# Rework of the edge phase's PSUM layout (logits, softmax and sum banks), and of when its gathers, one-hot tiles and pending groups are issued

A Trainium2 kernel in Tile, reviewed for correctness before it was run.

## The reference

~~~python
import numpy as np
import jax
import jax.numpy as jnp
def _softmax(x, axis=-1):
    return jax.nn.softmax(x, axis=axis)
def _gelu(x):
    return jax.nn.gelu(x, approximate=True)
def _silu(x):
    return jax.nn.silu(x)
def _sigmoid(x):
    return jax.nn.sigmoid(x)
def _layernorm(x, axis=-1, eps=1e-05):
    m = jnp.mean(x, axis=axis, keepdims=True)
    v = jnp.var(x, axis=axis, keepdims=True)
    return (x - m) / jnp.sqrt(v + eps)
def _scatter_add(tgt, idx, src, axis=0):
    return tgt.at[idx].add(src)
def _segment_sum(src, seg, n):
    return jax.ops.segment_sum(src, seg, n)
kernel_name = 'mk_gnn_preln_d1_gnn_r8_851e41'
def setup_inputs(seed: int=0):
    np.random.seed(seed)
    _w = jnp.asarray
    def _rec_inputs():
        import jax
        import jax.numpy as jnp
        _gk = jax.random.key(seed)
        x = -0.000202 + 1 * jax.random.normal(jax.random.fold_in(_gk, 1), (12500, 128), jnp.float32)
        src = jax.random.randint(jax.random.fold_in(_gk, 2), (200000,), 0, 12500, jnp.int32)
        dst = jnp.minimum((12500 * jax.random.uniform(jax.random.fold_in(_gk, 3), (200000,)) ** 2.0).astype(jnp.int32), 99999)
        _o = jnp.argsort(dst, stable=True)
        src = src[_o]
        dst = dst[_o]
        edge_attr_64 = 0.000155561 + 1.00019 * jax.random.normal(jax.random.fold_in(_gk, 11), (200000, 64), jnp.float32)
        return (x, src, dst, edge_attr_64)
    x, src, dst, edge_attr_64 = _rec_inputs()
    def _L0_gnn_setup():
        import jax, jax.numpy as jnp
        import numpy as np
        N_NODES, N_EDGES = (6250, 75000)
        NODE_DIM, EDGE_DIM = (128, 64)
        H, HD = (4, 32)
        key = jax.random.key(seed)
        k = jax.random.split(key, 6)
        node_features = jax.random.normal(k[0], (N_NODES, NODE_DIM), jnp.float32)
        edge_indices = jax.random.randint(k[1], (2, N_EDGES), 0, N_NODES, jnp.int32)
        edge_features = jax.random.normal(k[2], (N_EDGES, EDGE_DIM), jnp.float32)
        W_node = jax.random.normal(k[3], (H * HD, NODE_DIM), jnp.float32) / np.sqrt(NODE_DIM).astype(np.float32)
        W_edge = jax.random.normal(k[4], (H * HD, EDGE_DIM), jnp.float32) / np.sqrt(EDGE_DIM).astype(np.float32)
        a = jax.random.normal(k[5], (H, 3 * HD), jnp.float32)
        return {'node_features': node_features, 'edge_indices': edge_indices, 'edge_features': edge_features, 'W_node': W_node, 'W_edge': W_edge, 'a': a}
    _L0_gnn_all = _L0_gnn_setup()
    _L0_gnn_in = {k: v for k, v in _L0_gnn_all.items() if k in ('W_node', 'W_edge', 'a')}
    del _L0_gnn_all
    return {'x': x, 'src': src, 'dst': dst, 'edge_attr_64': edge_attr_64, 'L0_gnn_W_node': _L0_gnn_in['W_node'], 'L0_gnn_W_edge': _L0_gnn_in['W_edge'], 'L0_gnn_a': _L0_gnn_in['a']}
def reference(x, src, dst, edge_attr_64, L0_gnn_W_node, L0_gnn_W_edge, L0_gnn_a):
    import jax
    import jax.numpy as jnp
    def _L0_gnn_ref(node_features, edge_indices, edge_features, W_node, W_edge, a):
        import jax, jax.numpy as jnp
        import numpy as np
        N_NODES, N_EDGES = (6250, 75000)
        NODE_DIM, EDGE_DIM = (128, 64)
        H, HD = (4, 32)
        num_nodes = node_features.shape[0]
        num_edges = edge_indices.shape[1]
        h = (node_features @ W_node.T).reshape(num_nodes, H, HD)
        e = (edge_features @ W_edge.T).reshape(num_edges, H, HD)
        src, tgt = (edge_indices[0], edge_indices[1])
        h_src = h[src]
        h_tgt = h[tgt]
        att_in = jnp.concatenate([h_src, h_tgt, e], axis=-1)
        att = jnp.sum(att_in * a, axis=-1)
        att = jnp.where(att > 0, att, 0.2 * att)
        m = jnp.maximum(jax.ops.segment_max(att, tgt, num_segments=num_nodes), 0.0)
        ex = jnp.exp(att - m[tgt])
        ones = jnp.ones((num_edges,), node_features.dtype)
        deg = jax.ops.segment_sum(ones, tgt, num_segments=num_nodes)
        denom = jax.ops.segment_sum(ex, tgt, num_segments=num_nodes) + (num_edges - deg)[:, None] * jnp.exp(-m)
        w = ex / denom[tgt]
        h_prime = jax.ops.segment_sum(w[:, :, None] * h_src, tgt, num_segments=num_nodes)
        return h_prime.reshape(num_nodes, H * HD)
    edge_index = jnp.stack([src, dst])
    h = jnp.maximum(_layernorm(x, axis=-1), 0.0)
    x = x + _L0_gnn_ref(h, edge_index, edge_attr_64, L0_gnn_W_node, L0_gnn_W_edge, L0_gnn_a)
    return x
_drawn_inputs = setup_inputs
def setup_inputs(seed=0):
    import zlib
    import numpy as np
    out = dict(_drawn_inputs(seed))
    spreads = {}
    factors = {}
    for name, (base, spread) in spreads.items():
        noise = np.random.default_rng([zlib.crc32(name.encode()), seed]).standard_normal(out[name].shape)
        drawn = base * np.exp(spread * noise) if base else spread * noise
        out[name] = jnp.asarray(drawn.astype(out[name].dtype))
    for name, factor in factors.items():
        out[name] = (out[name] * factor).astype(out[name].dtype)
    return out
~~~

## The kernel before

This version deadlocked:

~~~text
DeadlockException: Deadlock detected!
Tile hot_20370 (needed by I-20372, InstTensorScalarPtr from kernel.py::582) is waiting for a slot of tag 'hot' (without tag= or offset=, a tile's tag is its name) of pool 'work' (bufs=3); all of that tag's slots are held by hot_20240, hot_20339, hot_20352.
If the tiles on a line above must be live at the same time, raise bufs= for their tag or give some of them another tag.
  line 906, in kernel: with _tile.TileContext(nc) as tc:
~~~

Parts that the change does not touch are left out, as marked.

~~~python
from contextlib import ExitStack
import concourse.bass as bass
import concourse.tile as tile
from concourse import mybir
from concourse.masks import make_identity
from concourse._compat import with_exitstack
F32 = mybir.dt.float32
BF16 = mybir.dt.bfloat16
I32 = mybir.dt.int32
AF = mybir.ActivationFunctionType
OP = mybir.AluOpType
AX = mybir.AxisListType
P = 128
H, HD = 4, 32
HW = HD + 1
D = H * HD
EPS = 1e-5
SLOPE = 0.2
LN2 = 0.6931471805599453
R_CNT, R_SRC, ROW = H * HW, H * HW + 1, H * HW + 5
J = 4
GE = J * P
NE = GE - 1
WIN = 96
SPAN = 92
QG = 4
SBG = 16
PIECES = 3
SIDE = PIECES * H
NODE_T = 9
AT_ONCE = 4
RAW, MORE = 4, 2
QUADS = 8
SETS = max(NODE_T, QG * J)
PAD = 1 << 20
# ... lines 36 to 56 left out
):
    nc = tc.nc
    NP = x.shape[0]
    G = dst_rows.shape[0]
    NT = NP // P
    assert NT * P == NP >= N + WIN and x.shape[1] == D == P
    consts = ctx.enter_context(tc.tile_pool(name="consts", bufs=1))
    dram = ctx.enter_context(tc.tile_pool(name="dram", bufs=1, space=bass.MemoryType.DRAM))
    table = dram.tile([NP, ROW], F32, name="table")
    side = dram.tile([NP, SIDE], BF16, name="side")
    ident = consts.tile([P, P], F32, name="ident")
    make_identity(nc, ident)
    eps = consts.tile([P, 1], F32, name="eps")
    nc.vector.memset(eps, EPS)
    part = consts.tile([P, 1], F32, name="part")
    nc.gpsimd.iota(part, pattern=[[0, 1]], base=0, channel_multiplier=1,
                   allow_small_or_imprecise_dtypes=True)
    lane = consts.tile([P, WIN], F32, name="lane")
    nc.gpsimd.iota(lane, pattern=[[1, WIN]], base=0, channel_multiplier=0,
                   allow_small_or_imprecise_dtypes=True)
    ones = consts.tile([P, P], F32, name="ones")
    nc.vector.memset(ones, 1.0)
    srci = consts.tile([P, G, J], I32, name="srci")
    slot = consts.tile([P, G, J], F32, name="slot")
    node_at = consts.tile([P, G], F32, name="node_at")
    is_last = consts.tile([P, G, J], BF16, name="is_last")
    base_row = consts.tile([1, G], I32, name="base_row")
    base_side = consts.tile([1, G], I32, name="base_side")
    cont = consts.tile([1, G], F32, name="cont")
    thru = consts.tile([1, G], F32, name="thru")
    flag = consts.tile([1, 1], I32, name="flag")
# ... lines 88 to 93 left out
    ga_all = consts.tile([P, QUADS, QG, J, ROW], F32, name="ga")
    GA, GATHERED = {}, set()
# ... lines 96 to 114 left out
    with tc.manual_schedule():
# ... lines 116 to 125 left out
        wcat = consts.tile([P, ROW], F32, name="wcat")
        heads_of = lambda t: t[:, 0:H * HW].rearrange("p (h w) -> p h w", w=HW)
        wblk = consts.tile([P, 2 * H], F32, name="wblk")
        with tc.tile_pool(name="prep", bufs=1) as prep, tc.tile_pool(
            name="prep_ps", bufs=1, space=bass.MemoryType.PSUM
        ) as prep_ps:
            wn = prep.tile([P, D], F32, name="wn")
            nc.scalar.dma_start(wn, w_node)
            we = prep.tile([P, P], F32, name="we")
            nc.scalar.dma_start(we, w_edge2)
            ab = prep.tile([P, 3, H], F32, name="ab")
# ... lines 137 to 140 left out
            ws_ps = prep_ps.tile([P, 2, H], F32, name="ws_ps")
            nc.tensor.matmul(ws_ps, wn, ab[:, 0:2, :], start=True, stop=True)
            we_ps = prep_ps.tile([P, H], F32, name="we_ps")
# ... lines 144 to 150 left out
        def statistics(pool, rows, T):
            assert nc.vector.BN_STATS_DIM == 6
            stats = pool.tile([P, SETS, 6], F32, name="stats")
# ... lines 154 to 158 left out
            both = pool.tile([P, SETS, 2], F32, name="both")
            nc.vector.tensor_tensor(both[:, :T, :], two[:, :, 0, 1:3], two[:, :, 1, 1:3], op=OP.add)
            apart = pool.tile([P, SETS], F32, name="apart")
# ... lines 162 to 165 left out
            rstd = pool.tile([P, SETS], F32, name="rstd")
            nc.scalar.activation(rstd[:, :T], apart[:, :T], AF.Sqrt, bias=eps, scale=1 / D)
            nc.vector.reciprocal(rstd[:, :T], rstd[:, :T])
            shift = pool.tile([P, SETS], F32, name="shift")
# ... lines 170 to 178 left out
        RAWS = {}
# ... lines 180 to 193 left out
        def converted(q, psum, turn_pool, copy):
# ... lines 195 to 197 left out
            def turned_over(i):
                hT_ps = psum.tile([P, 512], F32, name="acc")
# ... lines 200 to 202 left out
                hT = turn_pool.tile([P, J, P], F32, name="hT_e", bufs=2)
# ... lines 204 to 206 left out
            for i in range(m):
# ... lines 208 to 210 left out
                for k in range(J // 2):
                    row_ps = psum.tile([P, 512], F32, name="acc")
                    row_ps = row_ps.rearrange("p (j e) -> p j e", j=2)
                    for j in range(2):
                        nc.tensor.matmul(row_ps[:, j, :ROW], made[i][:, 2 * k + j, :],
                                         wcat, start=True, stop=True)
                    nc.scalar.copy(ga[:, i, 2 * k:2 * k + 2, :], row_ps[:, :, :ROW])
            rows = ga[:, :m].rearrange("p g j r -> p (g j) r")
            nc.scalar.copy(
                rows[:, :, 0:H * HW].rearrange("p t (h w) -> p t h w", w=HW)[:, :, :, HD],
                ones[:, 0:1].unsqueeze(2).to_broadcast([P, m * J, H]))
            nc.scalar.copy(rows[:, :, R_CNT], ones[:, 0:m * J])
            yield
        stay = ctx.enter_context(tc.tile_pool(name="stay", bufs=1))
        raw_pool = ctx.enter_context(tc.tile_pool(name="raw", bufs=2))
        load = ctx.enter_context(tc.tile_pool(name="load", bufs=3))
        EA, DB, PW = {}, {}, {}
        first = stay.tile([1, G], F32, name="first")
        last = stay.tile([1, G], F32, name="last")
        def fetch_edges(q):
            g0, m = quads[q]
            ea = EA[q] = load.tile([P, QG, 2, P], F32, name="ea")
            nc.sync.dma_start(ea[:, :m], edge_t[:, g0:g0 + m])
            db = DB[q] = load.tile([WIN, QG, GE], I32, name="db", bufs=2)
            nc.sync.dma_start(db[:, :m, :], dst.rearrange("(g e) -> g e", e=GE)[g0:g0 + m]
                              .unsqueeze(0).to_broadcast([WIN, m, GE]))
        with tc.tile_pool(name="node", bufs=2) as node, tc.tile_pool(
            name="node_ps", bufs=2, space=bass.MemoryType.PSUM
        ) as node_ps, tc.tile_pool(name="index", bufs=1) as index, tc.tile_pool(
            name="index_ps", bufs=1, space=bass.MemoryType.PSUM
        ) as index_ps:
            di = index.tile([P, G, J], I32, name="di")
            ends_i = index.tile([1, 2, G], I32, name="ends_i")
# ... lines 244 to 246 left out
            def indexed():
                own = index.tile([1, G], F32, name="own")
# ... lines 249 to 262 left out
                for k, of in enumerate((first, last)):
                    w = index_ps.tile([P, G], F32, name=f"wide{k}")
                    nc.tensor.matmul(w, ones[0:1, :], of, start=True, stop=True)
                    wide_ps.append(w)
                yield
                nc.vector.tensor_scalar(node_at, wide_ps[0], part, None, op0=OP.add)
                yield
                nc.vector.tensor_tensor(slot, di, wide_ps[0].unsqueeze(2).to_broadcast([P, G, J]),
# ... lines 271 to 275 left out
                yield
                nc.vector.tensor_scalar(slot[0:1, :, 0], cont, -1.0, None, op0=OP.add)
                nc.vector.tensor_copy(is_last[0:1, :, 0], thru)
                yield
# ... lines 280 to 283 left out
            XT, HN, MV = {}, {}, {}
            tgt = node.tile([P, NT, H], F32, name="tgt", bufs=1)
            def load_nodes(b):
                if b < len(sets):
                    t0, T = sets[b]
                    XT[b] = node.tile([P, NODE_T, D], F32, name="xt", bufs=5)
# ... lines 290 to 293 left out
            def node_scaled(b):
                if b < len(sets):
                    HN[b] = node.tile([P, NODE_T, D], F32, name="hn", bufs=2)
                    yield from scaled(HN[b], XT.pop(b), sets[b][1], *MV.pop(b))
            waiting = []
            def turn_nodes(b, t1, m, row):
                hT_ps = node_ps.tile([P, 512], F32, name="hT_ps")
# ... lines 301 to 303 left out
                hT = node.tile([P, 3, P], F32, name="hT")
                nc.vector.tensor_copy(hT[:, :m, :], hT_ps[:, :m, :])
                waiting.append((b, t1, m, hT, row))
            def node_values():
                b, t1, m, hT, row = waiting.pop(0)
                row_ps = node_ps.tile([P, 512], F32, name="row_ps")
                row_ps = row_ps[:, 0:3 * 160].rearrange("p (t r) -> p t r", r=160)
                for t in range(m):
                    nc.tensor.matmul(row_ps[:, t, :ROW], hT[:, t, :], wcat, start=True, stop=True)
                nc.scalar.copy(row[:, t1:t1 + m, :], row_ps[:, :m, :ROW])
                t0, T = sets[b]
                if t1 + m < T:
                    return
                one = row[:, :T, 0:H * HW].rearrange("p t (h w) -> p t h w", w=HW)[:, :, :, HD]
                nc.vector.tensor_copy(tgt[:, t0:t0 + T, :], one)
                nc.vector.memset(one, 1.0)
                nc.vector.memset(row[:, :T, R_CNT:R_CNT + 1], 1.0)
                nc.sync.dma_start(by_tile(table, t0, T), row[:, :T, :])
            def pieces():
                tp = node.tile([P, NT, PIECES, H], BF16, name="tp", bufs=1)
                for k in range(PIECES):
                    nc.vector.tensor_copy(tp[:, :, k, :], tgt)
                    if k < PIECES - 1:
                        nc.vector.tensor_tensor(tgt, tgt, tp[:, :, k, :], op=OP.subtract)
                nc.sync.dma_start(side.rearrange("(p t) c -> p (t c)", p=P),
# ... lines 329 to 336 left out
            for b, (t0, T) in enumerate(sets):
                load_nodes(b + 4)
                if b >= len(sets) - 3 and b - len(sets) + 3 < min(2, nq):
                    fetch_edges(b - len(sets) + 3)
                row = node.tile([P, NODE_T, ROW], F32, name="row")
# ... lines 342 to 356 left out
                together(later, soon)
            assert not early
            node_values()
            pieces()
            together(index_steps)
            together(norm_raw)
    per = SBG // QG
    ends = [2, 2], [3, 3, 2, 2, 2, 2]
    amid = max(nq - sum(ends[0]) - sum(ends[1]), 0)
    supers = []
    for m in ends[0] + [n for _, n in blocks(amid, per)] + ends[1]:
        q0 = sum(supers[-1]) if supers else 0
        supers += [(q0, min(m, nq - q0))] if q0 < nq else []
    of_quad = {q: s for s, (q0, m) in enumerate(supers) for q in range(q0, q0 + m)}
    assert sorted(of_quad) == list(range(nq))
    with tc.tile_pool(name="work", bufs=2) as work, \
            tc.tile_pool(name="turned", bufs=1) as turned, \
            tc.tile_pool(name="ps", bufs=1, space=bass.MemoryType.PSUM) as ps:
        XW, LG, AT, U, DR = {}, {}, {}, {}, {}
        const_ps = ps.tile([P, WIN + G + QG * H], F32, name="const_ps")
        lane_ps, node_ps = const_ps[:, 0:WIN], const_ps[:, WIN:WIN + G]
        share_ps = const_ps[0:WIN, WIN + G:].rearrange("p (g h) -> p g h", h=H)
        nc.vector.tensor_copy(lane_ps, lane)
        nc.vector.tensor_copy(node_ps, node_at)
        tops = consts.tile([1, H, len(supers) + 1], F32, name="tops")
        nc.vector.memset(tops, 0.0)
        def groups(s):
            q0, m = supers[s]
            g0 = quads[q0][0]
            return g0, quads[q0 + m - 1][0] + quads[q0 + m - 1][1] - g0
        U8 = mybir.dt.uint8
        def windows(of, size, g, n):
            return nc.values_load_multi_w_load_instructions(
                of[0:1, g:g + n], engines=[mybir.EngineType.SP], min_val=0, max_val=(N - 1) * size,
                skip_runtime_bounds_check_because="a destination's row, and that is a node")[1]
        as_bytes = lambda d: d.bitcast(U8)
        rows_at = lambda d, at, size, rows=SPAN: as_bytes(d.rearrange("n c -> (n c)"))[
            bass.ds(at, rows * size)].rearrange("(n c) -> n c", c=size)
        moved = lambda q: WIN if q >= nq - 2 else SPAN
        def fetch_windows(q):
            g0, m = quads[q]
            pw = PW[q] = load.tile([SPAN, QG, SIDE], BF16, name="pw")
            xw = XW[q] = work.tile([WIN, QG, D], F32, name="xw", bufs=8)
# ... lines 400 to 403 left out
            for i in range(m):
                nc.sync.dma_start(as_bytes(xw[0:moved(q), i, :]), rows_at(x, at[i], 4 * D, moved(q)))
        def fetch(q):
            if q not in EA:
                fetch_edges(q)
            fetch_windows(q)
            if q not in GATHERED:
                GATHERED.add(q)
                gather(q, table, ROW, raws(q), quads[q][1])
        def fetch_rows(s):
            g0, m = groups(s)
            dr = DR[s] = turned.tile([SBG * H, NE + 2], I32, name="dr", bufs=2)
            nc.sync.dma_start(dr[0:H * m, :],
                              dst_rows[g0:g0 + m, :].unsqueeze(0).to_broadcast([H, m, NE + 2]))
        def open_logits(q):
            if q == supers[of_quad[q]][0]:
                fetch_rows(of_quad[q])
            if q + 2 < nq:
                fetch(q + 2)
            AT[q] = work.tile([SPAN, QG, GE], BF16, name="at")
            LG[q] = ps.tile([P, QG, J, PIECES, H], F32, name="lg")
        def logits(q, i):
            g0, m = quads[q]
            if i >= m:
                return
            ea, db, at, lg = EA[q], DB[q], AT[q], LG[q]
            sw = PW[q][:, i, :]
            nc.vector.tensor_tensor(
# ... lines 432 to 434 left out
            for w in range(2):
                for j in (2 * w, 2 * w + 1):
                    nc.tensor.matmul(lg[:, i, j].rearrange("p k h -> p (k h)"),
                                     at[:, i, j * P:(j + 1) * P], sw,
                                     start=i + j == 0, stop=False, skip_group_check=True)
                nc.tensor.matmul(lg[:, i, 2 * w:2 * w + 2, 0, :], ea[:, i, w, :], wblk,
                                 start=False, stop=True, skip_group_check=True)
        def add_sources(q):
            s = of_quad[q]
            g0, m = quads[q]
            s0, sm = groups(s)
            if s not in U:
                U[s] = turned.tile([P, J, SBG * H], F32, name="U", bufs=2)
            u = U[s][:, :, 0:sm * H].rearrange("p j (h g) -> p g j h", h=H)[:, g0 - s0:g0 - s0 + m]
            st = work.tile([P, QG, J, H], F32, name="st")
            nc.vector.tensor_reduce(st[:, :m], LG[q][:, :m].rearrange("p g j k h -> p g j h k"),
                                    AX.X, OP.add)
            nc.vector.tensor_tensor(u, st[:, :m], GA[q][:, :m, :, R_SRC:R_SRC + H], op=OP.add)
            for kept in (EA, DB, PW, AT, LG):
                del kept[q]
        class acc_pool:
            @staticmethod
            def tile(shape, dtype, name):
                return ps.tile(shape, dtype, name=name, bufs=3)
        XS = {}
        def run_on(n):
            unread = ps.tile([P, QG, J, PIECES, H], F32, name="lg")
            unread = unread.rearrange("p i j k h -> p (i j k h)")[:, 0:P]
            for _ in range(n):
                nc.tensor.matmul(unread, ident, ones, start=True, stop=True)
        def softmax(s):
            g0, m = groups(s)
            R = m * H
            dr = DR.pop(s)
            kp = turned.tile([SBG * H, GE + 1], F32, name="kp")
            nc.vector.tensor_tensor(kp[:R, 1:GE], dr[:R, 1:NE + 1], dr[:R, 0:NE], op=OP.is_equal)
            nc.vector.memset(kp[:R, GE:GE + 1], 0.0)
            same, same_next = kp[:R, 1:GE], kp[:R, 2:GE + 1]
            flush()
            u = U.pop(s)
            t_ps = ps.tile([SBG * H, GE], F32, name="t_ps")
            for j in range(J):
                nc.tensor.transpose(t_ps[:R, j * P:(j + 1) * P], u[:, j, :R], ident)
            low = turned.tile([P, NE], F32, name="low")
# ... lines 479 to 481 left out
            nc.vector.tensor_tensor(att, att, low[:R], op=OP.max)
            run = turned.tile([SBG * H, GE], F32, name="run")
            nc.vector.memset(run[:R, 0:1], 0.0)
            run_e = run[:R, 1:GE]
            nc.vector.tensor_tensor_scan(run_e, same, att, initial=0.0, op0=OP.mult, op1=OP.max)
            nc.scalar.copy(low[:R], att)
            ex_ps = ps.tile([P, 2 * J * SBG * H], F32, name="ex_ps", bufs=2)
            other = ex_ps[:, J * SBG * H:]
            row_ps = other[0:1, 0:R]
            nc.tensor.matmul(row_ps, run[:R, GE - 1:GE], ident[:R, :R], start=True, stop=True)
            yield
            ends = turned.tile([1, H, SBG + 1], F32, name="ends")
            nc.vector.tensor_copy(ends[:, :, 0], tops[:, :, s])
            for h in range(H):
                nc.vector.tensor_tensor_scan(ends[:, h, 1:m + 1], thru[:, g0:g0 + m],
                                             row_ps[:, h * m:(h + 1) * m], initial=tops[:, h, s:s + 1],
                                             op0=OP.mult, op1=OP.max)
            nc.vector.tensor_copy(tops[:, :, s + 1], ends[:, :, m])
            into = turned.tile([1, SBG * H], F32, name="into")
            nc.vector.tensor_tensor(into[:, :R].rearrange("o (h g) -> o h g", h=H), ends[:, :, 0:m],
                                    cont[:, g0:g0 + m].unsqueeze(1).to_broadcast([1, H, m]), op=OP.mult)
            col_ps = other[0:R, 0:1]
            nc.tensor.matmul(col_ps, into[:, :R], ones[0:1, 0:1], start=True, stop=True)
            if s == len(supers) - 1:
                run_on(8)
            yield
            col = turned.tile([SBG * H, 1], F32, name="col")
            nc.vector.tensor_copy(col[:R], col_ps)
            nc.vector.tensor_tensor_scan(att, same, att, initial=col[:R], op0=OP.mult, op1=OP.max)
            top = att
            nc.vector.tensor_tensor_scan(top[:, ::-1], same_next[:, ::-1], att[:, ::-1],
                                         initial=0.0, op0=OP.mult, op1=OP.max)
            ex = turned.tile([SBG * H, GE], F32, name="ex")
# ... lines 515 to 517 left out
            fac = turned.tile([SBG * H, 1], F32, name="fac")
# ... lines 519 to 521 left out
            diag = turned.tile([SBG * H, SBG * H], F32, name="diag")
            nc.vector.tensor_scalar(diag[:R, :R], ident[:R, :R], fac[:R], None, op0=OP.mult)
            yield
            for j in range(J):
                nc.tensor.transpose(ex_ps[:, j * SBG * H:j * SBG * H + R], ex[:R, j * P:(j + 1) * P],
                                    ident[:R, :R])
            other = acc_pool.tile([P, 512], F32, name="acc")
            fac_ps = other[:, 0:R]
            nc.tensor.matmul(fac_ps, ones[:R, :], diag[:R, :R], start=True, stop=True)
            facs = turned.tile([P, SBG * H], F32, name="facs", bufs=2)
            nc.scalar.copy(facs[:, :R], fac_ps)
            top_ps = other[:, 512 - J * SBG * H:].rearrange("p (j r) -> p j r", j=J)[:, :, 0:R]
            for j in range(J):
                nc.tensor.transpose(top_ps[:, j, :], run[:R, j * P:(j + 1) * P], ident[:R, :R])
            if s == len(supers) - 1:
                run_on(1)
            xs = turned.tile([P, J, SBG * (H + 1)], F32, name="xs", bufs=2)
            nc.vector.memset(xs[:, :, 0:m], 1.0)
            nc.scalar.copy(xs[:, :, m:m + R], top_ps)
            XS[s] = ex_ps[:, 0:J * SBG * H].rearrange("p (j r) -> p j r", j=J), xs, facs
            yield
        begun, divisions = [], []
        state = {}
        under_way = lambda q: 2 if supers[3][0] <= q < nq - 2 else 1
        def complete(left=0):
            due = list(divisions)
            divisions.clear()
            while len(begun) > left:
                complete_group(*begun.pop(0))
            for division in due:
                divide(*division)
        def complete_group(q, i, ga, hot, pt, acc, fc):
            g0, m = quads[q]
            g = g0 + i
            if g:
                before = state["before"]
                nc.vector.tensor_tensor(
                    ga[0:1, i, 0, 0:H * HW].rearrange("p (h w) -> p h w", w=HW),
                    before[:, 0:H * HW].rearrange("p (h w) -> p h w", w=HW),
                    fc.unsqueeze(2).to_broadcast([1, H, HW]), op=OP.mult)
                nc.scalar.copy(ga[0:1, i, 0, R_CNT:R_CNT + 1], before[:, R_CNT:R_CNT + 1])
            nc.tensor.matmul(acc, hot[:, i, 0, :], ga[:, i, 0, :], start=False, stop=True)
            nc.scalar.copy(pt[:, i, :], acc)
            state["before"] = pt[WIN:WIN + 1, i, :]
            parts = {nq - 1: (2, 3), nq - 2: (2,), nq - 3: (3,)}.get(q, ())
            if i + 1 in parts or i == m - 1:
                lo = max([k for k in parts if k <= i], default=0)
                den = work.tile([WIN, QG, H], F32, name="den")[0:moved(q)]
                nc.scalar.activation(den[:, lo:i + 1, :], pt[0:moved(q), lo:i + 1, R_SRC:R_SRC + H],
                                     AF.Exp, scale=-1.0)
                divisions.append((q, pt, den, lo, i + 1))
        FREE = 2
        HOT, RES = {}, {}
        def marks(q):
            g0, m = quads[q]
            hot = work.tile([P, QG, J, WIN + 1], F32, name="hot", bufs=3)
            nc.scalar.copy(hot[:, :m, :, WIN], is_last[:, g0:g0 + m, :])
            if q >= nq - FREE:
                for i in range(m):
                    for j in range(J):
                        nc.gpsimd.tensor_scalar(hot[:, i, j, 0:WIN], lane, slot[:, g0 + i, j:j + 1],
                                                None, op0=OP.is_equal)
            return hot
        def sums(q):
            g0, m = quads[q]
            s = of_quad[q]
            s0, sm = groups(s)
            ga = GA.pop(q)
            heads = lambda t: t[:, :, 0:sm * H].rearrange("p j (h g) -> p j h g", h=H)
            ex, xs, facs = XS[s]
            fc = facs[WIN:WIN + 1, 0:sm * H].rearrange("p (h g) -> p h g", h=H)
            pt = work.tile([WIN + 1, QG, ROW], F32, name="pt", bufs=3)
            hot = HOT.pop(q) if q in HOT else marks(q)
            beside = xs[:, :, 0:sm * (H + 1)].rearrange("p j (h g) -> p g j h", g=sm)
            nc.scalar.copy(ga[:, :m, :, R_CNT:R_SRC + H], beside[:, g0 - s0:g0 - s0 + m])
            def weigh(i):
                if i < m:
                    val = ga[:, i, :, 0:H * HW].rearrange("p j (h w) -> p j h w", w=HW)
                    weight = heads(ex)[:, :, :, g0 + i - s0]
                    nc.vector.tensor_tensor(
                        val, val, weight.unsqueeze(3).to_broadcast([P, J, H, HW]), op=OP.mult)
            ahead = 1 if q >= nq - 2 else 0
            for i in range(ahead):
                weigh(i)
            for i in range(m):
                g = g0 + i
                if q == nq - 1 - FREE and i == 1:
                    for k in range(FREE):
                        HOT[nq - FREE + k] = marks(nq - FREE + k)
                weigh(i + ahead)
                if q < nq - FREE:
                    nc.vector.tensor_tensor(
                        hot[:, i, :, 0:WIN], lane_ps.unsqueeze(1).to_broadcast([P, J, WIN]),
                        slot[:, g, :].unsqueeze(2).to_broadcast([P, J, WIN]), op=OP.is_equal)
                if i % 2 == 0:
                    bank = ps.tile([P, 512], F32, name="acc", bufs=3)
                acc = bank[0:WIN + 1, i % 2 * 256:i % 2 * 256 + ROW]
                for j in range(1, J):
                    nc.tensor.matmul(acc, hot[:, i, j, :], ga[:, i, j, :], start=j == 1, stop=False)
                complete(under_way(q) - 1)
                begun.append((q, i, ga, hot, pt, acc, fc[:, :, g - s0]))
                yield
        def divide(q, pt, den, lo, hi):
# ... lines 625 to 628 left out
            others = work.tile([WIN, QG], F32, name="others")[0:R]
            nc.vector.tensor_scalar(others[:, :n], pt[:, :, R_CNT], -1.0, float(E),
                                    op0=OP.mult, op1=OP.add)
            nc.vector.tensor_tensor(den, den, others[:, :n].unsqueeze(2).to_broadcast([R, n, H]),
                                    op=OP.mult)
            val = pt[:, :, 0:H * HW].rearrange("p g (h w) -> p g h w", w=HW)
            nc.vector.tensor_tensor(den, den, val[:, :, :, HD], op=OP.add)
            nc.vector.reciprocal(share_ps[0:R, :n, :], den)
            if not lo:
                RES[q] = work.tile([WIN, QG, D], F32, name="res")[0:R]
            res = RES[q][:, lo:hi]
            nc.vector.tensor_tensor(
                res[:, :n, :].rearrange("p g (h d) -> p g h d", d=HD), val[:, :, :, 0:HD],
                share_ps[0:R, :n, :].unsqueeze(3).to_broadcast([R, n, H, HD]), op=OP.mult)
            add = nc.gpsimd if q == nq - 2 or q == nq - 3 and lo else nc.vector
            add.tensor_tensor(res[:, :n, :], res[:, :n, :], xw, op=OP.add)
            at = windows(base_row, 4 * D, quads[q][0] + lo, n)
            for i in range(n):
                nc.sync.dma_start(rows_at(out, at[i], 4 * D, R), as_bytes(res[:, i, :]))
        def all_logits(q):
            flush()
            open_logits(q)
            for i in range(QG):
                logits(q, i)
                yield
            state["logits"] = q
        def flush():
            if "logits" in state:
                add_sources(state.pop("logits"))
        def late(q, copy=nc.scalar.copy):
            return [converted(q, acc_pool, work, copy)]
        def normed(q):
            return several(2, raw_statistics(raw_pool, q), raw_scaled(q))
        def checked():
            bad = turned.tile([1, 2, G], F32, name="bad")
# ... lines 664 to 674 left out
            fell = turned.tile([P, -(-G // P)], F32, name="fell")
            nc.vector.memset(fell, 0.0)
            for k, (g0, n) in enumerate(blocks(G, P)):
                rows = turned.tile([P, NE + 1], I32, name="rows")
                nc.scalar.dma_start(rows[:n], dst_rows[g0:g0 + n, 0:NE + 1])
                yield
                falls = turned.tile([P, NE], F32, name="low")
# ... lines 682 to 684 left out
            fell_ps = acc_pool.tile([P, 512], F32, name="acc")[0:1, 0:fell.shape[1]]
            nc.tensor.matmul(fell_ps, ones[:, 0:1], fell, start=True, stop=True)
            worst = turned.tile([1, 3], F32, name="worst")
# ... lines 688 to 690 left out
            yield
            nc.vector.tensor_tensor(worst[:, 2:3], worst[:, 0:1], worst[:, 1:2], op=OP.add)
            nc.vector.tensor_scalar(worst[:, 2:3], worst[:, 2:3], 0.5, None, op0=OP.is_gt)
            nc.vector.tensor_copy(flag, worst[:, 2:3])
            yield
        with tc.manual_schedule():
            for q in range(min(2, nq)):
                fetch(q)
            on_vector = nc.vector.tensor_copy
            assert supers[0] == (0, 2) and supers[1] == (2, 2)
            held = [(q, i) for q in range(raw, min(QUADS, nq)) for i in range(raws(q), quads[q][1])]
            GATHERED.update(range(raw, QUADS))
            def some(*numbers):
                for n in numbers:
                    for _ in range(min(n, len(held))):
                        held_gather(*held.pop(0), table, ROW)
                    yield
            together(some(2, 0, 1, 0, 1), *late(0, on_vector), normed(1))
            together(some(1, 0, 1, 0, 1), *late(1, on_vector), all_logits(0), normed(2))
            together(some(0, 0, 1), all_logits(1), raw_statistics(raw_pool, 3))
            check_steps = checked()
            for s, (q0, m) in enumerate(supers):
                ahead = list(range(q0 + m, sum(supers[s + 1]))) if s + 1 < len(supers) else []
                now, ahead = ahead[:1], ahead[1:]
                beside = [sums(q0 - 1)] if s not in (0, 2) else [] if s else late(2) + [raw_scaled(3)]
                beside += late(raw) if s == 1 else []
                if s == len(supers) - 1:
                    for _ in range(2):
                        next(beside[0])
                if not s:
                    beside.insert(0, some(1, 1, 1, 1, 1, len(held)))
                together(*beside, *map(all_logits, now), softmax(s))
                assert not held
                for k in range(m if s == 1 else m - 1):
                    now, ahead = ahead[:1], ahead[1:]
                    together(sums(q0 + k), *map(all_logits, now), *([] if s else [normed(raw)]))
                    if s > 4:
                        next(check_steps, None)
                if s < 2:
                    complete()
                for a in ahead:
                    together(all_logits(a))
                if not s:
                    together(*late(3))
            flush()
            together(check_steps)
            last_sums = sums(nq - 1)
            next(last_sums)
            redo = nc.values_load(flag[0:1, 0:1], min_val=0, max_val=1)
# ... lines 740 to 745 left out
def tile_any_order(ctx, tc, x, src, dst, edge_t, table, side, wblk, ident, part, out, by_tile, E):
    nc = tc.nc
    NP, EP = x.shape[0], src.shape[0]
    NT = NP // P
    pool = ctx.enter_context(tc.tile_pool(name="any", bufs=1))
    psum = ctx.enter_context(tc.tile_pool(name="any_ps", bufs=1, space=bass.MemoryType.PSUM))
    dram = ctx.enter_context(tc.tile_pool(name="any_dram", bufs=1, space=bass.MemoryType.DRAM))
    states = dram.tile([NP + P, ROW], F32, name="states")
    zero = pool.tile([P, 9, ROW], F32, name="zero")
# ... lines 755 to 758 left out
    trash = pool.tile([P, 1], F32, name="trash")
    nc.vector.tensor_scalar(trash, part, float(NP), None, op0=OP.add)
    mid = pool.tile([P, 1], F32, name="mid")
    nc.vector.memset(mid, 63.0 * LN2)
    power = pool.tile([P, 1], F32, name="power")
    nc.scalar.activation(power, part, AF.Exp, bias=mid, scale=-LN2)
    bound = pool.tile([P, 1], F32, name="bound")
# ... lines 766 to 769 left out
    with tc.For_i(0, EP // (2 * P), 1) as pair:
        eT = pool.tile([P, 1, P], F32, name="any_eT")
        nc.sync.dma_start(eT, pairs[:, bass.ds(pair, 1), :])
        lg = psum.tile([P, 2, H], F32, name="any_lg")
        nc.tensor.matmul(lg, eT[:, 0, :], wblk, start=True, stop=True)
        for c in range(2):
            si = pool.tile([P, 1], I32, name="any_si")
            di = pool.tile([P, 1], I32, name="any_di")
            nc.sync.dma_start(si, src_c[bass.ds(pair * 2 + c, 1)].rearrange("c p o -> (c p) o"))
            nc.sync.dma_start(di, dst_c[bass.ds(pair * 2 + c, 1)].rearrange("c p o -> (c p) o"))
            dfl = pool.tile([P, 1], F32, name="any_df")
            nc.vector.tensor_scalar(dfl, di, float(NP - 1), None, op0=OP.min)
            nc.vector.tensor_copy(di, dfl)
            ga = pool.tile([P, ROW], F32, name="any_ga")
            tg = pool.tile([P, SIDE], BF16, name="any_tg")
            st = pool.tile([P, ROW], F32, name="any_st")
            for o, i, ix in ((ga, table, si), (tg, side, di),
                             (st, states[0:NP], di)):
                nc.gpsimd.indirect_dma_start(
                    out=o, out_offset=None, in_=i,
                    in_offset=bass.IndirectOffsetOnAxis(ap=ix[:, 0:1], axis=0))
            dT = psum.tile([P, P], F32, name="any_dT")
            nc.tensor.transpose(dT, dfl.to_broadcast([P, P]), ident)
            same = pool.tile([P, P], F32, name="any_same")
            nc.vector.tensor_tensor(same, dT, dfl.to_broadcast([P, P]), op=OP.is_equal)
            att = pool.tile([P, H], F32, name="any_att")
            nc.vector.tensor_tensor(att, lg[:, c, :], ga[:, R_SRC:R_SRC + H], op=OP.add)
            for k in range(PIECES):
                nc.vector.tensor_tensor(att, att, tg[:, k * H:(k + 1) * H],
                                        op=OP.add)
            nc.vector.scalar_tensor_tensor(att, att, SLOPE, att, op0=OP.mult, op1=OP.max)
            aT = psum.tile([P, H, P], F32, name="any_aT")
            for h in range(H):
                nc.tensor.transpose(aT[:, h, :], att[:, h:h + 1].to_broadcast([P, P]), ident)
            masked = pool.tile([P, H, P], F32, name="any_masked")
            nc.vector.tensor_tensor(masked, aT, same.unsqueeze(1).to_broadcast([P, H, P]), op=OP.mult)
            top = pool.tile([P, H], F32, name="any_top")
            nc.vector.tensor_reduce(top, masked, AX.X, OP.max)
            old = st[:, R_SRC:R_SRC + H]
            nc.vector.tensor_tensor(top, top, old, op=OP.max)
            ex = pool.tile([P, 2, H], F32, name="any_ex")
            nc.vector.tensor_tensor(ex[:, 0, :], att, top, op=OP.subtract)
            nc.vector.tensor_tensor(ex[:, 1, :], old, top, op=OP.subtract)
            nc.scalar.activation(ex, ex, AF.Exp)
            val = ga[:, 0:H * HW].rearrange("p (h w) -> p h w", w=HW)
            nc.vector.tensor_tensor(val, val, ex[:, 0, :].unsqueeze(2).to_broadcast([P, H, HW]),
                                    op=OP.mult)
            nc.vector.tensor_copy(ga[:, R_SRC:R_SRC + 1], power)
            sums = psum.tile([P, ROW], F32, name="any_sums")
            nc.tensor.matmul(sums[:, 0:R_SRC + 1], same, ga[:, 0:R_SRC + 1], start=True, stop=True)
            acc = st[:, 0:H * HW].rearrange("p (h w) -> p h w", w=HW)
            nc.vector.tensor_tensor(acc, acc, ex[:, 1, :].unsqueeze(2).to_broadcast([P, H, HW]),
                                    op=OP.mult)
            nc.vector.tensor_tensor(st[:, 0:R_SRC], st[:, 0:R_SRC], sums[:, 0:R_SRC], op=OP.add)
            nc.vector.tensor_copy(old, top)
            late = pool.tile([P, 2], F32, name="any_late")
            nc.vector.tensor_tensor(late[:, 0:1], dfl, trash, op=OP.subtract)
            nc.vector.scalar_tensor_tensor(late[:, 1:2], sums[:, R_SRC:R_SRC + 1], bound,
                                           late[:, 0:1], op0=OP.is_lt, op1=OP.mult)
            ati = pool.tile([P, 1], I32, name="any_ati")
# ... lines 830 to 833 left out
    for t0, T in blocks(NT, 9):
        tab = pool.tile([P, 9, ROW], F32, name="any_tab")
        nc.sync.dma_start(tab[:, :T, :], by_tile(states[0:NP], t0, T))
        xt = pool.tile([P, 9, D], F32, name="any_xt")
        nc.sync.dma_start(xt[:, :T, :], by_tile(x, t0, T))
        others = pool.tile([P, 9], F32, name="any_others")
        nc.vector.tensor_scalar(others[:, :T], tab[:, :T, R_CNT], -1.0, float(E),
                                op0=OP.mult, op1=OP.add)
        den = pool.tile([P, 9, H], F32, name="any_den")
# ... lines 843 to 848 left out
        res = pool.tile([P, 9, D], F32, name="any_res")
# ... lines 850 to 854 left out
_INS = ['x', 'src', 'dst', 'edge_attr_64', 'L0_gnn_W_node', 'L0_gnn_W_edge', 'L0_gnn_a']
def laid_out(x, src, dst, edge, w_node, w_edge, a):
    import numpy as np
    N, E = x.shape[0], src.shape[0]
    G = -(-E // NE)
    NP = -(-(N + WIN) // P) * P
# ... lines 861 to 891 left out
def kernel(**inputs):
# ... lines 893 to 899 left out
    for name, v in laid_out(*[_np.asarray(inputs[n]) for n in _INS]).items():
        v = _np.ascontiguousarray(v)
        arrays[f"in_{name}_dram"] = v
        args.append(nc.dram_tensor(f"in_{name}_dram", v.shape, _mybir.dt.from_np(v.dtype), kind="ExternalInput").ap())
    N, E = inputs["x"].shape[0], inputs["src"].shape[0]
    args.append(nc.dram_tensor("out_0_dram", arrays["in_x_dram"].shape, _mybir.dt.float32, kind="ExternalOutput").ap())
# ... lines 906 to 910 left out
~~~

## The change

The change gives every group's sum its own PSUM bank, so that one group can start accumulating while another still waits for its carried row. The extra bank comes from packing both softmax halves into `ex_all` and moving the small row and column transposes into the unused end of `lg_all`. The table gather for quad q+2 moves one step later, and the next quad's last-edge marks and softmax tops are copied early. The two-deep pipeline now ends at `nq - 4`, so that three `hot` slots suffice where the last two one-hot tiles are built ahead.

~~~diff
--- before.py
+++ after.py
@@ -377,8 +377,10 @@
         lane_ps, node_ps = const_ps[:, 0:WIN], const_ps[:, WIN:WIN + G]
         share_ps = const_ps[0:WIN, WIN + G:].rearrange("p (g h) -> p g h", h=H)
         nc.vector.tensor_copy(lane_ps, lane)
         nc.vector.tensor_copy(node_ps, node_at)
+        lg_all = ps.tile([P, 512], F32, name="lg_all")
+        ex_all = ps.tile([P, 2, J * SBG * H], F32, name="ex_all")
         tops = consts.tile([1, H, len(supers) + 1], F32, name="tops")
         nc.vector.memset(tops, 0.0)
         def groups(s):
             q0, m = supers[s]
@@ -406,9 +408,10 @@
         def fetch(q):
             if q not in EA:
                 fetch_edges(q)
             fetch_windows(q)
-            if q not in GATHERED:
+        def gather_table(q):
+            if q < nq and q not in GATHERED:
                 GATHERED.add(q)
                 gather(q, table, ROW, raws(q), quads[q][1])
         def fetch_rows(s):
             g0, m = groups(s)
@@ -420,9 +423,10 @@
                 fetch_rows(of_quad[q])
             if q + 2 < nq:
                 fetch(q + 2)
             AT[q] = work.tile([SPAN, QG, GE], BF16, name="at")
-            LG[q] = ps.tile([P, QG, J, PIECES, H], F32, name="lg")
+            LG[q] = lg_all[:, 0:QG * J * PIECES * H].rearrange(
+                "p (i j k h) -> p i j k h", i=QG, j=J, k=PIECES)
         def logits(q, i):
             g0, m = quads[q]
             if i >= m:
                 return
@@ -454,13 +458,12 @@
                 del kept[q]
         class acc_pool:
             @staticmethod
             def tile(shape, dtype, name):
-                return ps.tile(shape, dtype, name=name, bufs=3)
+                return ps.tile(shape, dtype, name=name, bufs=4)
         XS = {}
         def run_on(n):
-            unread = ps.tile([P, QG, J, PIECES, H], F32, name="lg")
-            unread = unread.rearrange("p i j k h -> p (i j k h)")[:, 0:P]
+            unread = lg_all[:, 0:P]
             for _ in range(n):
                 nc.tensor.matmul(unread, ident, ones, start=True, stop=True)
         def softmax(s):
             g0, m = groups(s)
@@ -484,11 +487,10 @@
             nc.vector.memset(run[:R, 0:1], 0.0)
             run_e = run[:R, 1:GE]
             nc.vector.tensor_tensor_scan(run_e, same, att, initial=0.0, op0=OP.mult, op1=OP.max)
             nc.scalar.copy(low[:R], att)
-            ex_ps = ps.tile([P, 2 * J * SBG * H], F32, name="ex_ps", bufs=2)
-            other = ex_ps[:, J * SBG * H:]
-            row_ps = other[0:1, 0:R]
+            ex_ps = ex_all[:, s % 2]
+            row_ps = lg_all[0:1, 512 - SBG * H:512 - SBG * H + R]
             nc.tensor.matmul(row_ps, run[:R, GE - 1:GE], ident[:R, :R], start=True, stop=True)
             yield
             ends = turned.tile([1, H, SBG + 1], F32, name="ends")
             nc.vector.tensor_copy(ends[:, :, 0], tops[:, :, s])
@@ -499,9 +501,9 @@
             nc.vector.tensor_copy(tops[:, :, s + 1], ends[:, :, m])
             into = turned.tile([1, SBG * H], F32, name="into")
             nc.vector.tensor_tensor(into[:, :R].rearrange("o (h g) -> o h g", h=H), ends[:, :, 0:m],
                                     cont[:, g0:g0 + m].unsqueeze(1).to_broadcast([1, H, m]), op=OP.mult)
-            col_ps = other[0:R, 0:1]
+            col_ps = lg_all[0:R, 511 - SBG * H:512 - SBG * H]
             nc.tensor.matmul(col_ps, into[:, :R], ones[0:1, 0:1], start=True, stop=True)
             if s == len(supers) - 1:
                 run_on(8)
             yield
@@ -541,9 +543,9 @@
             XS[s] = ex_ps[:, 0:J * SBG * H].rearrange("p (j r) -> p j r", j=J), xs, facs
             yield
         begun, divisions = [], []
         state = {}
-        under_way = lambda q: 2 if supers[3][0] <= q < nq - 2 else 1
+        under_way = lambda q: 2 if supers[3][0] <= q < nq - 4 else 1
         def complete(left=0):
             due = list(divisions)
             divisions.clear()
             while len(begun) > left:
@@ -581,20 +583,29 @@
                     for j in range(J):
                         nc.gpsimd.tensor_scalar(hot[:, i, j, 0:WIN], lane, slot[:, g0 + i, j:j + 1],
                                                 None, op0=OP.is_equal)
             return hot
+        def tops_beside(q):
+            g0, m = quads[q]
+            s = of_quad[q]
+            s0, sm = groups(s)
+            xs = XS[s][1][:, :, 0:sm * (H + 1)].rearrange("p j (h g) -> p g j h", g=sm)
+            nc.scalar.copy(GA[q][:, :m, :, R_CNT:R_SRC + H], xs[:, g0 - s0:g0 - s0 + m])
+            BESIDE.add(q)
+        BESIDE = set()
         def sums(q):
             g0, m = quads[q]
             s = of_quad[q]
             s0, sm = groups(s)
-            ga = GA.pop(q)
+            ga = GA[q]
             heads = lambda t: t[:, :, 0:sm * H].rearrange("p j (h g) -> p j h g", h=H)
             ex, xs, facs = XS[s]
             fc = facs[WIN:WIN + 1, 0:sm * H].rearrange("p (h g) -> p h g", h=H)
             pt = work.tile([WIN + 1, QG, ROW], F32, name="pt", bufs=3)
             hot = HOT.pop(q) if q in HOT else marks(q)
-            beside = xs[:, :, 0:sm * (H + 1)].rearrange("p j (h g) -> p g j h", g=sm)
-            nc.scalar.copy(ga[:, :m, :, R_CNT:R_SRC + H], beside[:, g0 - s0:g0 - s0 + m])
+            if q not in BESIDE:
+                tops_beside(q)
+            BESIDE.discard(q)
             def weigh(i):
                 if i < m:
                     val = ga[:, i, :, 0:H * HW].rearrange("p j (h w) -> p j h w", w=HW)
                     weight = heads(ex)[:, :, :, g0 + i - s0]
@@ -607,16 +618,18 @@
                 g = g0 + i
                 if q == nq - 1 - FREE and i == 1:
                     for k in range(FREE):
                         HOT[nq - FREE + k] = marks(nq - FREE + k)
+                if i == 2 and q + 1 < nq - FREE and q >= supers[2][0]:
+                    HOT[q + 1] = marks(q + 1)
+                    if of_quad[q + 1] == s:
+                        tops_beside(q + 1)
                 weigh(i + ahead)
                 if q < nq - FREE:
                     nc.vector.tensor_tensor(
                         hot[:, i, :, 0:WIN], lane_ps.unsqueeze(1).to_broadcast([P, J, WIN]),
                         slot[:, g, :].unsqueeze(2).to_broadcast([P, J, WIN]), op=OP.is_equal)
-                if i % 2 == 0:
-                    bank = ps.tile([P, 512], F32, name="acc", bufs=3)
-                acc = bank[0:WIN + 1, i % 2 * 256:i % 2 * 256 + ROW]
+                acc = acc_pool.tile([P, 512], F32, name="acc")[0:WIN + 1, 0:ROW]
                 for j in range(1, J):
                     nc.tensor.matmul(acc, hot[:, i, j, :], ga[:, i, j, :], start=j == 1, stop=False)
                 complete(under_way(q) - 1)
                 begun.append((q, i, ga, hot, pt, acc, fc[:, :, g - s0]))
@@ -648,8 +661,10 @@
         def all_logits(q):
             flush()
             open_logits(q)
             for i in range(QG):
+                if i == 1:
+                    gather_table(q + 2)
                 logits(q, i)
                 yield
             state["logits"] = q
         def flush():
~~~

## The check

The check is the build for the chip, then a run in the instruction-level simulator with its race detector on. The run must end, and the outputs must be finite and agree with the reference within bounds. The ways it can end:

A. it passes
B. a data race: two accesses to the same memory (SBUF, PSUM or DRAM) that nothing orders, a PSUM bank conflict among them
C. a semaphore race: a wait that different increments can meet, or an increment or clear that is not ordered with a wait and can change what the wait sees
D. deadlock or hang: instructions wait on each other for ever, whether the build finds the cycle, the simulator stops, or the run times out
E. NaN or inf turns up in an output or on the way
F. wrong values: finite, but they differ from the reference by more than the check allows
G. a read of memory that was never written or still holds another tile's data, or an access out of bounds
H. the build refuses the kernel: no space, an operand or instruction that the hardware rules do not allow, or a check of the builder such as low-precision accumulation
I. the chip stops the program with an error

## The review, before the run

Sizes: E = 200000 and NE = 511 give G = 392 and nq = 98 quads of four groups. The supers are 2, 2, twenty of 4, then 3, 3, 2, 2, 2, 2.

**`hot` slots (bufs=3), the old deadlock.** Previously (94,3) was still pending when sums(95) built the tiles for 96 and 97, so four were live. Now `under_way(94)` and `under_way(95)` are 1. At q=95, i=0, `complete(0)` issues the last read of hot(94). At i=1 only 95, 96 and 97 are live, which is three.
- The new early `marks(q + 1)` runs at i=2. With two under way, (q-1,3) is completed at i=1, so two tiles are live.
- `q + 1 < nq - FREE` keeps the early marks off 96 and 97.

**PSUM space.** `const_ps` is 96+392+16 = 504 columns, one bank. `lg_all`, `ex_all` (2×256 columns) and `t_ps` take one bank each, and `acc` takes four. The total is exactly 8.

**`acc` accumulation.** Group i+1 issues `start=j == 1` before `complete` adds group i's j=0 product. In a shared bank that start would clear the open group's written bits, by the Trainium skill's page "PSUM — Partial Sum Buffer". Each group now owns a bank. At most three are live in sums (two pending plus the new one). Softmax's `other` comes after `complete` and is released within its step, so four suffice.

**`lg_all` shared with `row_ps` and `col_ps`.** This deserves the least trust.
- Logits use columns 0–191, `col_ps` column 447, `row_ps` columns 448–511. Nothing overlaps.
- Both small matmuls have `start=True` and clear the bank's bits in quadrant 0, or in quadrants 0 and 1.
- They are issued between yields. Each `logits(q, i)` issues its at and ea products together, so none of its sums is open then.
- The next group's first product finds clear bits and overwrites, and its ea product accumulates on bits just set. Data already finished stays.
- Lg matmuls carry `skip_group_check=True`. The small ones do not, but they start and stop alone.
- `run_on` overwrites columns 0–127, only in the last super. No logits run beside that softmax, and its `flush()` has already read the last ones.
- PE writes and DVE reads of this bank belong to one tile, so Tile orders them.

**`ex_all` halves.** softmax(s) writes half s%2 while sums of s-1 read the other half. The last reader of s-2 was issued beside softmax(s-1) or before it. Same-bank accesses are serialised within the tile.

**`ga_all` ring of 8.** `gather_table(q + 2)` overwrites the slot of q-6.
- In a regular stretch, logits(q) runs beside sums(q-5), whose i=1 step completes (q-6,3).
- `together(sums(...), all_logits)` lists sums first, and the gather sits at i=1 of the logits, so it comes after that read.
- At the 7→8 change, (7,3) survives sums(8) i=0 and is completed at i=1, before the gather of 15. The shorter supers at the end keep the same or a larger margin.
- `fetch(0)` and `fetch(1)` no longer reach the gather. `held` starts at `raw`, so earlier quads appear fully converted and that call looks empty. The body of `gather` is not shown, so `GA[0]` being set elsewhere is an inference.

**Early tops.** `tops_beside(q + 1)` runs only within the same super. By then `add_sources` has read the R_SRC columns and `xs` exists. complete_group's later write of row 0's count comes afterwards, and `BESIDE` prevents a second copy that would erase it.

**Other slots.** xw(q+2) waits for divide(q-6), and db(q+2) waits for logits(q,3). Both wait on the SP queue for DVE work that needs nothing queued behind them. `den` has at most two live and `pt` fits in three. `facs` and `xs` alternate over two slots.

**Shapes and numerics.** The `lg_all` rearrange gives the old [P,4,4,3,4] view. The products are unchanged, and every column read has been written.

A 0.73, B 0.03, C 0.01, D 0.09, E 0.02, F 0.06, G 0.02, H 0.04, I 0.00

Forecast: A

## The result

The version passed the check. It also gave the right result on a Trainium2 chip.

## Why

Why it holds, place by place. quads and `together` lie in lines left out. With G = 392 and `QG = 4`, quads are taken as four groups each, so nq = 98.

**`hot`, three slots.** The earlier version's deadlock decides this one. Its message names line 582, which is `nc.gpsimd.tensor_scalar(hot[:, i, j, 0:WIN], ...)` in `marks`. That path runs only for quads 96 and 97.
- In the old code `under_way(95)` was 2. At step i=0 of sums(95), `complete(1)` left (94,3) pending.
- At i=1 the code first calls `marks(96)` and `marks(97)`. Only afterwards does `complete` issue the last read of hot(94).
- The waiter, the tile for 97, therefore comes first in code order. The last uses of all three holders, 94, 95 and 96, come after it.
- Now `q < nq - 4` makes `under_way(95)` 1, and (94,3) is completed at i=0. Three tiles remain at i=1. Leaving the bound at `nq - 2` would keep four.
- The early `marks(q + 1)` at i=2 meets at most one older live tile.

**`acc`, one bank per group.** Group i+1's product with `start=j == 1` is issued before `complete` adds group i's j=0 product. The start clears written bits over the whole bank on the quadrants it writes (Trainium skill, "PSUM — Partial Sum Buffer"). The line `acc = acc_pool.tile([P, 512], F32, name="acc")[0:WIN + 1, 0:ROW]` gives each group its own bank. Under the old `i % 2 * 256` packing, the late j=0 product of groups 0 and 2 would by that page overwrite the sum instead of adding to it. That is not run, because the old build stopped first. Two pending groups and one new one fit in `bufs=4`.

**`lg_all`.**
- Logits use columns 0–191, `col_ps` column 447 and `row_ps` columns 448–511.
- The starts clear bits, and columns that their matmuls do not write keep their data. A `row_ps` value written before a `yield` survives a new quad's `start=i + j == 0`.
- Finished logits likewise survive the small matmuls. No logits sum is open at a switch, because `logits` is called as a plain function and cannot yield.
- Had a `yield` stood between the `at` products and the `ea` product, a `row_ps` start could have turned that addition into an overwrite in quadrant 0 (not run).
- `run_on` writes columns 0–127 only in the last super, after `flush()` has read the logits.

**`ex_all`.** `ex_all[:, s % 2]` alternates. Except at s = 0 and s = 2, softmax(s) runs beside sums of the previous super's last quad, which still reads the other half. If `together` steps its generators in the listed order, that quad's last `weigh` is issued before the new transposes, so the alternation is not shown to protect a value.

**`ga_all`.** This is one constant tile, so no slot wait protects a value if the code orders the overwrite too early. In the regular stretch logits(q) runs beside sums(q-5), and the gather of q+2 takes the place of q-6, if the ring goes by q modulo `QUADS`. With two groups under way, (q-6,3) is completed at i=1. `gather_table(q + 2)` stands at i=1 of the logits, which are listed after the sums. The old place, in `fetch` at i=0, would come before that read (not run).

**Early tops.** The test `of_quad[q + 1] == s` guarantees that `XS` exists and that `add_sources` has read the R_SRC columns.

**PSUM space.** `const_ps`, `lg_all`, `ex_all`, `t_ps` and four `acc` make eight banks.

One build, one simulator run and one chip run passed. No part was removed alone, so the runs do not show which of the other edits was needed. The body of `gather` and the order inside `together` are inferred.

## On a chip

A simulator pass leaves open whether the chip's PSUM written bits, kept per 32-partition quadrant and column, and its bank collisions act as the simulator has them where several users share `lg_all` and `ex_all`. This rests on the Trainium skill's "PSUM — Partial Sum Buffer" page and on the code. The chip run shown gave the right result, which answers it for that run of this version on these inputs.

## The review in hindsight

The forecast was right. The step that decided it was the slot count at the end: "At q=95, i=0, `complete(0)` issues the last read of hot(94). At i=1 only 95, 96 and 97 are live, which is three." It replays the printed deadlock with numbers and shows the fourth tile gone. The bit analysis of `lg_all` was also sound.

One reason is wrong, though harmless. The review says `BESIDE` "prevents a second copy that would erase it". The second copy would run at the start of sums(q+1), before any group of q+1 enters `begun`, so complete_group has not yet written that row's count. The set saves a repeated copy; it does not guard a value.

The ring argument for `ga_all` leans on `together` stepping its generators in the listed order. The review did not mark that as an inference, while it did mark the one about `GA[0]`.

## What to carry to other kernels

When a pipeline is made one stage deeper, recount the live tiles of every tag at the places where the code builds tiles ahead, and put the oldest reader and the new allocation in code order. When small matmuls move into a bank that other sums use, check that no sum in that bank is open when their start flag clears the bits. A start clears bits, and columns its matmul does not write keep their data, so finished columns may stay there; check that their reads are ordered against every matmul into that bank.
